# A change to a kernel

A Trainium2 kernel in raw Bass. Each change is traced through the code before it is run; then its result is given, and at the end why.

## The inputs

From the reference program:

~~~python
kernel_name = 'mk_flamingo_gated_d4_seqx_r4_87e1f9'
~~~

The reference program's inputs, by name, type and shape:

~~~text
x: float32 [2, 1024, 256]
ctx_1024: float32 [2, 77, 256]
mask_1x1xSxS2_ik0: int32 [1, 1, 1024, 77]
g_xattn: float32 [4]
g_ffn: float32 [4]
L0_xattn_Wq: float32 [256, 256]
L0_xattn_bq: float32 [256]
L0_xattn_Wk: float32 [256, 256]
L0_xattn_bk: float32 [256]
L0_xattn_Wv: float32 [256, 256]
L0_xattn_bv: float32 [256]
L0_xattn_Wo: float32 [256, 256]
L0_xattn_bo: float32 [256]
L0_ffn_gate_w: float32 [16, 256]
L0_ffn_Wg: float32 [16, 512, 256]
L0_ffn_Wu: float32 [16, 512, 256]
L0_ffn_Wd: float32 [16, 256, 512]
L0_ffn_Ws_g: float32 [512, 256]
L0_ffn_Ws_u: float32 [512, 256]
L0_ffn_Ws_d: float32 [256, 512]
L1_xattn_Wq: float32 [64, 256]
L1_xattn_bq: float32 [64]
L1_xattn_Wk: float32 [64, 256]
L1_xattn_bk: float32 [64]
L1_xattn_Wv: float32 [256, 256]
L1_xattn_bv: float32 [256]
L1_ffn_w1: float32 [1024, 256]
L1_ffn_conv_w: float32 [1024, 1, 3]
L1_ffn_conv_b: float32 [1024]
L1_ffn_w2: float32 [256, 1024]
L2_xattn_W: float32 [256, 256]
L2_xattn_b: float32 [256]
L2_ffn_w_up: float32 [1024, 256]
L2_ffn_w_down: float32 [256, 1024]
L3_xattn_w_q: float32 [256, 256]
L3_xattn_w_k: float32 [256, 256]
L3_xattn_w_v: float32 [256, 256]
L3_xattn_w_o: float32 [256, 256]
L3_ffn_wg: float32 [8, 256]
L3_ffn_w1: float32 [8, 512, 256]
L3_ffn_w3: float32 [8, 512, 256]
L3_ffn_w2: float32 [8, 256, 512]
~~~

## The kernel

This version passes the check below. Parts that the changes do not touch are left out, as marked.

~~~python
from contextlib import ExitStack
import numpy as np
import concourse.bass as bass
from concourse import mybir
F32 = mybir.dt.float32
F32R = mybir.dt.float32r
BF16 = mybir.dt.bfloat16
F16 = mybir.dt.float16
I32 = mybir.dt.int32
U32 = mybir.dt.uint32
ALU = mybir.AluOpType
ACT = mybir.ActivationFunctionType
AX = mybir.AxisListType
P = 128
B, S, D = 2, 1024, 256
# ... lines 16 to 25 left out
class Steps:
# ... lines 27 to 31 left out
    def last(self):
        return self.base + self.n
# ... lines 34 to 176 left out
class Rows:
# ... lines 178 to 181 left out
    def moments(self, dve, g):
        nv, st = self.K.nv, self.K.st
        lo, hi = self.groups[g]
        t = slice(lo, hi)
        v = Steps(self.s_vec, 7 * g)
        v.did(dve.tensor_tensor(nv[:, 0, t], st[:, t, 1], st[:, t, 4], ALU.add))
        v.did(dve.tensor_tensor(nv[:, 1, t], st[:, t, 1], st[:, t, 4], ALU.subtract))
        v.did(dve.tensor_tensor(nv[:, 2, t], st[:, t, 2], st[:, t, 5], ALU.add))
        dve.wait_ge(self.s_vec, v.last())
        v.did(dve.tensor_scalar(nv[:, 3, t], nv[:, 0, t], 0.5, None, ALU.mult))
        v.did(dve.tensor_tensor(nv[:, 4, t], nv[:, 1, t], nv[:, 1, t], ALU.mult))
        dve.wait_ge(self.s_vec, v.last())
        v.did(dve.scalar_tensor_tensor(nv[:, 5, t], nv[:, 4, t], D / 4.0, nv[:, 2, t], ALU.mult, ALU.add))
        dve.wait_ge(self.s_vec, v.last())
        v.did(dve.tensor_scalar(nv[:, 6, t], nv[:, 5, t], 1.0 / D, LN_EPS, ALU.mult, ALU.add))
# ... lines 197 to 217 left out
def multihead(nc, ctx, K, tag, layer, wq, wk, wv, wo, k_in, v_in, q_in, rest_in, bq=None, bk=None, bvc=None, bo=None,
# ... lines 219 to 230 left out
    with ExitStack() as c:
# ... lines 232 to 261 left out
        with nc.Block() as block:
# ... lines 263 to 278 left out
            def _(pe):
# ... lines 280 to 305 left out
                def scores(n):
# ... lines 307 to 321 left out
                def turn(n, which):
                    pe.wait_ge(p_ready, n + 1)
                    for r in which:
# ... lines 325 to 327 left out
                        elif n:
# ... lines 329 to 334 left out
                def values(n):
                    if n:
                        pe.wait_ge(on_ready, n)
                    for r, (lo, hi) in enumerate(rounds):
                        pe.wait_ge(pt_sb, 3 * n + r + 1)
                        for part in range(lo, hi):
                            w, h = rows[part], head0[part]
                            m = pe.matmul(ps[:, 6, h * HV:(h + 3) * HV], pT[0:w, n % 2, part, :],
                                          vblk[0:w, n // TB, part, :, :].rearrange("p j c -> p (j c)"),
                                          start=(part == 0), stop=(part == NC - 1), skip_group_check=True)
                    m.then_inc(o_ready, 1)
# ... lines 346 to 374 left out
                scores(0)
                pe.wait_ge(s_kt, KT)
                queries(0, 1, (4, 5))
                scores(1)
# ... lines 379 to 389 left out
                for n in range(NT):
# ... lines 391 to 396 left out
                    elif n + 2 < NT:
                        scores(n + 2)
# ... lines 399 to 407 left out
                    if n == TB - 2:
                        pe.wait_ge(s_kblk, KBLK + KT)
                        pe.wait_ge(q_sb, 8)
                        scores(n + 2)
                    values(n)
# ... lines 413 to 421 left out
            def _(act):
# ... lines 423 to 434 left out
                def exps(n):
                    act.wait_ge(p_in, n + 1)
                    if n >= 2:
                        act.wait_ge(pt_ps, 3 * (n - 1))
                    act.activation(pr[:, n % 2, :], sm[:, n % 2, :], ACT.Exp).then_inc(p_ready, 1)
# ... lines 440 to 460 left out
                exps(0)
# ... lines 462 to 466 left out
                for n in range(NT):
                    if n + 1 < NT:
                        exps(n + 1)
# ... lines 470 to 500 left out
            def _(dve):
# ... lines 502 to 506 left out
                def front(n):
                    dve.wait_ge(s_ready, n + 1)
                    if n >= 2:
                        dve.wait_ge(p_ready, n - 1)
                    sc = ps[:, 0:4, 0:G4].rearrange("p g (h k) -> p g h k", h=4)
                    smt = sm[:, n % 2, :].rearrange("p (g h k) -> p g h k", g=4, h=4)
                    mxt = mx[:, n % 2, :].rearrange("p (g h) -> p g h", g=4)
                    dve.tensor_reduce(mxt, sc, AX.X, ALU.max).then_inc(sh_step, 1)
                    dve.wait_ge(sh_step, n + 1)
                    dve.tensor_tensor(smt, sc, mxt.unsqueeze(3).broadcast_to([P, 4, 4, L]),
                                      ALU.subtract).then_inc(p_in, 1)
                    dve.wait_ge(p_in, n + 1)
                    dve.sem_inc(s_used, 1)
# ... lines 520 to 545 left out
                if first:
                    own_columns()
                    for g in range(4):
# ... lines 549 to 552 left out
                        norm.moments(dve, g)
# ... lines 554 to 563 left out
                else:
                    own_columns()
                    norm.moments(dve, 0)
                    norm.moments(dve, 1)
# ... lines 568 to 579 left out
                front(0)
# ... lines 581 to 583 left out
                front(1)
# ... lines 585 to 592 left out
                for n in range(NT):
                    if n + 2 < NT:
                        front(n + 2)
# ... lines 596 to 605 left out
class AlignSide:
# ... lines 607 to 644 left out
    def first_moments(self, dve):
        dve.wait_ge(self.stat, TB)
        self.norm.moments(dve, 0)
# ... lines 648 to 671 left out
    def scores(self, pe, g, bank):
        b = 4 * g // TB
        for i in range(4):
            t = 4 * g + i
            for k in range(KT):
                m = pe.matmul(self.K.ps[:, bank, i * L:(i + 1) * L], self.K.xnT[:, k, t * P:(t + 1) * P],
                              self.a[:, k, b * L:(b + 1) * L], start=(k == 0), stop=(k == KT - 1))
        return m
    def first_scores(self, pe):
        pe.wait_ge(self.s_copied, 2)
        self.scores(pe, 0, 0)
class TernaryWeights:
    F = 1024
    FT = F // P
    def __init__(self, K, ins, raw, tu, wv, part, sems):
        self.K, self.tu, self.wv, self.part = K, tu, wv, part
        self.loaded, self.s_part, self.s_set, self.s_sum = sems
# ... lines 689 to 693 left out
        self.steps = Steps(self.s_set)
# ... lines 695 to 701 left out
    def sum_end(self, dve):
        dve.wait_ge(self.s_part, 8)
        for n in range(2):
            self.steps.did(dve.tensor_reduce(self.wv[:, 0, n:n + 1], self.part[:, n, :], AX.X, ALU.add))
    def total(self, pe, bank):
        pe.wait_ge(self.s_set, 2)
        pe.matmul(self.K.ps[:, bank, 0:2], self.K.ones[:, :], self.wv[:, 0, :], start=True, stop=True).then_inc(self.s_sum, 1)
    def limits(self, dve, bank):
        dve.wait_ge(self.s_sum, 1)
        for row, sign in ((1, 1.0), (2, -1.0)):
            self.steps.did(dve.tensor_scalar(self.wv[:, row, :], self.K.ps[:, bank, 0:2], sign * 0.5 / (self.F * D), None, ALU.mult))
    def signs(self, dve, n, q, wneg, cols):
        s = self.steps
        dve.wait_ge(self.s_set, 4)
        s.did(dve.tensor_scalar(wneg, self.raw[n][:, cols], self.wv[:, 2, n:n + 1], None, ALU.is_lt))
        dve.wait_ge(self.s_set, s.last())
        s.did(dve.scalar_tensor_tensor(q[:, :, :].rearrange("p k f -> p (k f)")[:, cols], self.raw[n][:, cols],
                                       self.wv[:, 1, n:n + 1], wneg, ALU.is_gt, ALU.subtract))
def align_and_ternary(nc, ctx, K, tag, side, tw, layer, prefetch):
    F, FT, W = tw.F, tw.FT, 512
    NG = B * S // W
    ps = K.ps
    with ExitStack() as c:
        sm = sbuf(nc, c, tag + "sm", [P, NG, 4, L])
        pT = sbuf(nc, c, tag + "pT", [L, 2, W])
        table = sbuf(nc, c, tag + "table", [P, 2])
        av = sbuf(nc, c, tag + "av", [P, NG, 4, 4])
        td = sbuf(nc, c, tag + "td", [P, FT, D], F32R)
        xh = sbuf(nc, c, tag + "xh", [P, KT, B * S], F32R)
        xl = sbuf(nc, c, tag + "xl", [P, KT, B * S], F32R)
        h = sbuf(nc, c, tag + "h", [P, 4, W])
        hh = [sbuf(nc, c, tag + f"hh{i}", [P, FT, W], F32R) for i in range(2)]
        hl = [sbuf(nc, c, tag + f"hl{i}", [P, FT, W], F32R) for i in range(2)]
        sq = [K.xnT[:, i // 2, (i % 2) * W:(i % 2 + 1) * W] for i in range(3)]
        vec = sbuf(nc, c, tag + "vec", [P, NG, 5, 4])
        spread = sbuf(nc, c, tag + "spread", [P, 2, 2, NT])
        total = tw.raw[0][:, 0:2 * W].rearrange("p (i w) -> p i w", i=2)
        (a_tr, a_turned, a_ps, a_used, a_mx, a_in, a_p, a_sum, a_fac, a_tp, a_tb, a_y, a_x, a_st) = semaphores(
            nc, c, tag + "a_", "tr turned ps used mx in p sum fac tp tb y x st")
        (n_vec, n_pow, n_scale, rows, x_ps, x_hi, x_lo, u_ps, h_sb, h_hi, h_lo, hh_dve, h_sq, added, q_ps, vstep, rms, v_rdy,
         y_ps, x_done) = semaphores(
            nc, c, tag, "vec pow scale rows x_ps x_hi x_lo u_ps h_sb h_hi h_lo hh_dve h_sq added q_ps vstep rms v_rdy y_ps xd")
# ... lines 744 to 750 stand in the diff
        def on_act(n):
            return n % 2 == 0 if n < FT else n % 4 != 3
        def rounded_by_act(n):
            return sum(on_act(m) for m in range(n))
        def rounded_by_dve(n):
            return n - rounded_by_act(n)
        with nc.Block() as block:
            @block.sync
            def _(sp):
                sp.wait_ge(tw.s_set, 20)
                for dst, src, sem in prefetch:
                    sp.dma_start(dst, src).then_inc(sem, 16)
            @block.tensor
            def _(pe):
                def turn(u, sem):
                    for t in (2 * u, 2 * u + 1):
                        for k in range(KT):
                            m = pe.transpose(ps[:, 6 + u % 2, (2 * k + t % 2) * P:(2 * k + t % 2 + 1) * P],
                                             K.xn[:, t, k * P:(k + 1) * P], K.ident[:, :])
                    m.then_inc(sem, 1)
                def turn_a(u):
                    if u >= 6:
                        pe.wait_ge(side.by_pool, 2 * u - 2)
                    elif u >= 4:
# ... lines 775 to 801 stand in the diff
                    m.then_inc(a_tp, 1)
                def values(g):
                    pe.wait_ge(a_tb, g + 1)
                    for u in range(2):
                        n = 2 * g + u
                        if n >= 2:
                            pe.wait_ge(a_x, n - 1)
                        for j in range(2):
                            m = pe.matmul(ps[:, 4 + n % 2, j * D:(j + 1) * D], pT[:, g % 2, (2 * u + j) * P:(2 * u + j + 1) * P],
                                          K.ctx_nat[:, g * W // S, :], start=True, stop=True)
                        m.then_inc(a_y, 1)
# ... lines 813 to 828 stand in the diff
                        pe.wait_ge(h_sb, n - 2)
                        pe.wait_ge(h_hi, rounded_by_act(n - 2))
                    for k in range(KT):
                        for part_n, xs in enumerate((xh, xl)):
                            m = pe.matmul(ps[:, n % 3, :], tw.tu[:, k, f * P:(f + 1) * P], xs[:, k, g * W:(g + 1) * W],
                                          start=(k == 0 and part_n == 0), stop=(k == KT - 1 and part_n == 1))
                    m.then_inc(u_ps, 1)
                def squares(g):
                    pe.wait_ge(added, g * (FT - 1) + FT - 1)
                    if g:
                        pe.wait_ge(vstep, 3 * (g - 1) + 1)
                    else:
                        pe.wait_ge(a_tb, NG)
                    for j in range(4):
                        m = pe.matmul(ps[:, 3, 4 * g + j:4 * g + j + 1], total[:, g % 2, j * P:(j + 1) * P], K.ones[:, 0:1],
                                      start=(j == 0), stop=(j == 3), skip_group_check=True)
                    m.then_inc(q_ps, 1)
                def down(g, i):
                    n = 4 * g + i
                    if n == 0:
                        pe.wait_ge(tw.s_set, 20)
                    if i == 0:
                        pe.wait_ge(h_lo, g * FT + FT)
                    if n < 2:
                        pe.wait_ge(a_x, 7 + n)
                    elif n < 6:
                        pe.wait_ge(x_done, n - 1)
                    elif n < 8:
                        pe.wait_ge(x_lo, n + 1)
                    else:
                        pe.wait_ge(x_done, n - 3)
                    for f in range(FT):
                        for m_n, hs in enumerate((hh[g % 2], hl[g % 2])):
                            m = pe.matmul(ps[:, out_bank(n), 0:D], hs[:, f, i * P:(i + 1) * P], td[:, f, :],
                                          start=(f == 0 and m_n == 0), stop=(f == FT - 1 and m_n == 1))
                    m.then_inc(y_ps, 1)
                turn_a(2)
                turn_p(0)
                values(0)
# ... lines 868 to 894 stand in the diff
                        if g == 1 and f == 0:
                            turn_p(3)
                        if g == 1 and f == 1:
                            values(3)
                        if f == 3:
                            squares(g - 1)
                        if f in DOWN:
                            down(g - 1, DOWN.index(f))
                        if g < 3 and f == 4:
                            turn_x(2 * g + 2)
                            turn_x(2 * g + 3)
                down(NG - 1, 0)
                down(NG - 1, 1)
                squares(NG - 1)
                down(NG - 1, 2)
                down(NG - 1, 3)
            @block.scalar
            def _(act):
                def copy_a(u):
                    act.wait_ge(a_tr, u - 1)
                    act.activation(K.xnT[:, :, 2 * u * P:(2 * u + 2) * P],
                                   ps[:, 6 + u % 2, :].rearrange("p (k c) -> p k c", k=KT), ACT.Copy).then_inc(a_turned, 1)
                def exps(g):
                    act.wait_ge(a_in, g + 1)
                    act.activation(sm[:, g, :, :], sm[:, g, :, :], ACT.Exp).then_inc(a_p, 1)
                def copy_p(g):
                    act.wait_ge(a_tp, g + 1)
                    if g >= 2:
                        act.wait_ge(a_y, 2 * (g - 1))
                    act.activation(pT[:, g % 2, :], ps[0:L, 3, :], ACT.Copy).then_inc(a_tb, 1)
                def rows_x(g):
                    act.wait_ge(n_scale, 5 * g + 5)
                    for t in range(4 * g, 4 * g + 4):
                        act.activation(K.xn[:, t, :], K.x[:, t, :], ACT.Identity, bias=spread[:, 1, 1, t:t + 1],
                                       scale=spread[:, 1, 0, t:t + 1]).then_inc(rows, 1)
# ... lines 930 to 933 left out
                def hidden(g, f):
# ... lines 935 to 938 left out
                    act.activation(h[:, n % 4, :], ps[:, n % 3, :], ACT.Gelu).then_inc(h_sb, 1)
                    if on_act(n):
                        if g >= 2 and f == 0:
                            act.wait_ge(y_ps, 4 * (g - 1))
                        act.activation(hh[g % 2][:, f, :], ps[:, n % 3, :], ACT.Gelu).then_inc(h_hi, 1)
                    act.wait_ge(h_sb, n + 1)
                    if f == 0:
                        if g >= 2:
                            act.wait_ge(q_ps, g - 1)
                        act.activation(total[:, g % 2, :], h[:, n % 4, :], ACT.Square).then_inc(h_sq, 1)
                    else:
                        m = g * (FT - 1) + f - 1
                        if m >= 3:
                            act.wait_ge(added, m - 2)
                        act.activation(sq[m % 3], h[:, n % 4, :], ACT.Square).then_inc(h_sq, 1)
                act.activation(table[:, 0:1], K.ones[:, 0:1], ACT.Exp)
                exps(0)
                copy_a(2)
                copy_p(0)
# ... lines 958 to 985 stand in the diff
                for g in range(1, NG):
                    for f in range(FT):
                        hidden(g, f)
                        if g < 3 and f == 2:
                            rows_x(g + 1)
                        if g < 3 and f == 4:
                            high_part(2 * g + 2)
                            high_part(2 * g + 3)
            @block.gpsimd
            def _(pool):
                def spreads(g):
                    t = slice(4 * g, 4 * g + 4)
                    pool.wait_ge(n_vec, 8 * g + 8)
                    pool.tensor_tensor(spread[:, 1, :, t], spread[:, 0, :, t], K.powers[:, :, t], ALU.pow).then_inc(n_pow, 1)
                def add_square(g, f):
                    m = g * (FT - 1) + f - 1
                    pool.wait_ge(h_sq, g * FT + f + 1)
                    if f > 1:
                        pool.wait_ge(added, m)
                    pool.tensor_tensor(total[:, g % 2, :], total[:, g % 2, :], sq[m % 3], ALU.add).then_inc(added, 1)
                def root(g):
                    pool.wait_ge(vstep, 3 * g + 1)
                    pool.tensor_tensor(vec[:, g, 1, :], vec[:, g, 0, :], K.hpow[:, 0:4], ALU.pow).then_inc(rms, 1)
                side.norm.root(pool, 1)
                pool.wait_ge(side.norm.s_pow, 2)
                side.rows_on_pool(pool, TB + 4, TB + 6)
                spreads(0)
                side.rows_on_pool(pool, TB + 6, NT)
# ... lines 1014 to 1023 stand in the diff
            @block.vector
            def _(dve):
                def front(g):
                    sc = ps[:, SCORES[g], 0:4 * L].rearrange("p (i k) -> p i k", i=4)
                    b = g * W // S
                    if g:
                        dve.wait_ge(a_ps, g)
                    dve.tensor_tensor(sm[:, g, :, :], sc, side.cr[:, b * L:(b + 1) * L].unsqueeze(1).broadcast_to([P, 4, L]),
                                      ALU.add).then_inc(a_used, 1)
                    dve.wait_ge(a_used, g + 1)
                    dve.tensor_reduce(av[:, g, 0, :], sm[:, g, :, :], AX.X, ALU.max).then_inc(a_mx, 1)
                    dve.wait_ge(a_mx, g + 1)
                    dve.tensor_tensor(sm[:, g, :, :], sm[:, g, :, :], av[:, g, 0, :].unsqueeze(2).broadcast_to([P, 4, L]),
                                      ALU.subtract).then_inc(a_in, 1)
                fac = Steps(a_fac)
                def weigh(g):
                    dve.wait_ge(a_p, g + 1)
                    dve.tensor_reduce(av[:, g, 1, :], sm[:, g, :, :], AX.X, ALU.add).then_inc(a_sum, 1)
                    dve.wait_ge(a_sum, g + 1)
                    fac.did(dve.reciprocal(av[:, g, 2, :], av[:, g, 1, :]))
                    dve.wait_ge(a_fac, fac.last())
                    fac.did(dve.tensor_scalar(av[:, g, 3, :], av[:, g, 2, :], gate_a, None, ALU.mult))
                    dve.wait_ge(a_fac, fac.last())
                def attended(g, u):
                    n = 2 * g + u
                    dve.wait_ge(a_y, n + 1)
                    for j in range(2):
                        i = 2 * u + j
                        xt = K.x[:, 4 * g + i, :]
                        m = dve.scalar_tensor_tensor(xt, ps[:, 4 + n % 2, j * D:(j + 1) * D], av[:, g, 3, i:i + 1], xt,
                                                     ALU.mult, ALU.add)
                    m.then_inc(a_x, 1)
                    dve.wait_ge(a_x, n + 1)
                    for t in (2 * n, 2 * n + 1):
# ... lines 1058 to 1063 stand in the diff
                    t = slice(4 * g, 4 * g + 4)
                    dve.wait_ge(a_st, 4 * g + 4)
                    v = Steps(n_vec, 8 * g)
                    v.did(dve.tensor_tensor(nv[:, 0, t], st[:, t, 1], st[:, t, 4], ALU.add))
                    v.did(dve.tensor_tensor(nv[:, 1, t], st[:, t, 1], st[:, t, 4], ALU.subtract))
                    v.did(dve.tensor_tensor(nv[:, 2, t], st[:, t, 2], st[:, t, 5], ALU.add))
                    dve.wait_ge(n_vec, v.last())
                    v.did(dve.tensor_scalar(nv[:, 3, t], nv[:, 0, t], 0.5, None, ALU.mult))
                    v.did(dve.tensor_tensor(nv[:, 4, t], nv[:, 1, t], nv[:, 1, t], ALU.mult))
                    dve.wait_ge(n_vec, v.last())
                    v.did(dve.scalar_tensor_tensor(nv[:, 5, t], nv[:, 4, t], D / 4.0, nv[:, 2, t], ALU.mult, ALU.add))
                    dve.wait_ge(n_vec, v.last())
                    v.did(dve.tensor_scalar(spread[:, 0, 0, t], nv[:, 5, t], 1.0 / D, LN_EPS, ALU.mult, ALU.add))
                    v.did(dve.tensor_scalar(spread[:, 0, 1, t], nv[:, 5, t], 1.0 / D, None, ALU.mult))
                def scale_rows(g):
                    nv = K.nv
                    t = slice(4 * g, 4 * g + 4)
                    s = Steps(n_scale, 5 * g)
                    dve.wait_ge(n_pow, g + 1)
                    s.did(dve.tensor_tensor(nv[:, 0, t], spread[:, 1, 0, t], spread[:, 1, 1, t], ALU.mult))
                    dve.wait_ge(n_scale, s.last())
                    s.did(dve.tensor_scalar(nv[:, 1, t], nv[:, 0, t], 1e-8, None, ALU.add))
                    dve.wait_ge(n_scale, s.last())
                    s.did(dve.reciprocal(nv[:, 2, t], nv[:, 1, t]))
                    dve.wait_ge(n_scale, s.last())
                    s.did(dve.tensor_tensor(spread[:, 1, 0, t], nv[:, 2, t], spread[:, 1, 0, t], ALU.mult))
                    dve.wait_ge(n_scale, s.last())
                    s.did(dve.scalar_tensor_tensor(spread[:, 1, 1, t], nv[:, 3, t], -1.0, spread[:, 1, 0, t], ALU.mult, ALU.mult))
                def low_part(u):
                    dve.wait_ge(x_hi, u + 1)
                    hi = xh[:, :, 2 * u * P:(2 * u + 2) * P]
                    dve.tensor_tensor(xl[:, :, 2 * u * P:(2 * u + 2) * P],
                                      ps[:, 6 + u % 2, :].rearrange("p (k c) -> p k c", k=KT), hi.bitcast(F32),
                                      ALU.subtract).then_inc(x_lo, 1)
# ... lines 1098 to 1120 left out
                    dve.wait_ge(v_rdy, g + 1)
                def residual(g, i):
                    n = 4 * g + i
                    dve.wait_ge(y_ps, n + 1)
                    xt = K.x[:, n, :]
                    dve.scalar_tensor_tensor(xt, ps[:, out_bank(n), 0:D], vec[:, g, 4, i:i + 1], xt, ALU.mult,
                                             ALU.add).then_inc(x_done, 1)
                    dve.wait_ge(x_done, n + 1)
                    dve.bn_stats(K.st[:, n, :], xt)
                front(0)
                dve.wait_ge(side.stat, NT)
                side.norm.moments(dve, 1)
                weigh(0)
                down_signs(0)
                attended(0, 0)
                side.norm.shift(dve, 1)
                attended(0, 1)
                moments(0)
                down_signs(1)
# ... lines 1140 to 1174 stand in the diff
                        if g > 1 or f > 1:
                            split(g, f)
                        if g == 1 and f == 2:
                            moments(3)
                        if g == 2 and f == 1:
                            scale_rows(3)
                        if g < 3 and f == 4:
                            low_part(2 * g + 2)
                            low_part(2 * g + 3)
                        if f == 4:
                            root(g - 1)
                        if f == 5:
                            factors(g - 1)
                        if f >= 5:
                            residual(g - 1, f - 5)
                        if g >= 2 and f == 0:
                            residual(g - 2, 3)
                residual(NG - 2, 3)
                root(NG - 1)
                factors(NG - 1)
                for i in range(4):
                    residual(NG - 1, i)
class GateAhead:
# ... lines 1198 to 1218 left out
    def vector(self, dve, n):
        for g, (lo, hi) in enumerate(self.GROUPS[:4]):
            if n == hi:
                dve.wait_ge(self.stat, hi)
                self.norm.moments(dve, g)
# ... lines 1224 to 1229 left out
    def vector_end(self, dve):
        lo, hi = self.GROUPS[4]
        dve.wait_ge(self.stat, hi)
        self.norm.moments(dve, 4)
# ... lines 1234 to 1299 left out
class RouteAhead(GateAhead):
    def __init__(self, nc, ctx, K, tag, E, gw, gw_in, xn_dram, out_rows):
# ... lines 1302 to 1305 left out
        NTILE = self.NTILE
# ... lines 1307 to 1349 left out
class SigmoidAttention:
# ... lines 1351 to 1407 left out
    def scores(self, pe, g):
        K, b = self.K, g * 512 // S
        pe.wait_ge(self.turned, 2 * g + 2)
        if g >= 2:
            pe.wait_ge(self.s_z, g - 1)
        for k in range(KT):
            m = pe.matmul(K.ps[0:L, g % 2, :], self.a[:, k, b * L:(b + 1) * L], K.xnT[:, k, g * 512:(g + 1) * 512],
                          start=(k == 0), stop=(k == KT - 1))
        m.then_inc(self.s_ps, 1)
    def values(self, pe, g):
        b = g * 512 // S
        pe.wait_ge(self.s_z, g + 1)
        for u in range(2):
            n = 2 * g + u
            if n >= 2:
                pe.wait_ge(self.s_x, n - 1)
            for j in range(2):
                m = pe.matmul(self.K.ps[:, 2 + n % 2, j * D:(j + 1) * D],
                              self.zT[g % 2][:, (2 * u + j) * P:(2 * u + j + 1) * P], self.v[:, b, :], start=True, stop=True)
            m.then_inc(self.s_y, 1)
# ... lines 1428 to 1442 left out
class BitFfn:
# ... lines 1444 to 1446 left out
    def __init__(self, nc, ctx, K, tag, layer, ins, wneg, xd, act_s, side, tw, free):
        self.K, self.wneg, self.xd, self.act_s = K, wneg, xd, act_s
        self.side, self.tw, self.free = side, tw, free
# ... lines 1450 to 1471 left out
        (self.loaded, self.s_part, self.s_set, self.s_const, self.s_sum, self.stat, self.s_amax, self.s_max, self.s_xm, self.s_deq,
# ... lines 1473 to 1477 left out
        self.w_steps = Steps(self.s_set)
    def pair(self, k):
        return self.K.ps[:, 2 * k:2 * k + 2, :].rearrange("p a c -> p (a c)")
    def hidden(self, b, f):
        if b == 1 and f < 4:
            return self.K.xnT[:, f // 2, (f % 2) * S:(f % 2 + 1) * S]
        return self.act_s[:, f, :]
# ... lines 1485 to 1498 left out
    def total(self, pe, bank):
        pe.wait_ge(self.s_set, 2)
# ... lines 1501 to 1505 left out
    def thresholds(self, dve):
        s, wv = self.w_steps, self.wv
        dve.wait_ge(self.s_set, 3)
# ... lines 1509 to 1511 left out
    def negative(self, dve, n):
        dve.wait_ge(self.s_set, 6 + 2 * n)
        self.w_steps.did(dve.tensor_scalar(self.wneg, self.raw[:, n, :], self.wv[:, 3, n:n + 1], None, ALU.is_lt))
    def ternary(self, dve, n):
        dve.wait_ge(self.s_set, 7 + 2 * n)
# ... lines 1517 to 1519 left out
    def out_scale(self, dve):
        dve.wait_ge(self.s_set, 10)
        self.w_steps.did(dve.tensor_scalar(self.wv[:, 3, 1:2], self.wv[:, 1, 1:2], self.gate, None, ALU.mult))
    def moments(self, dve, g):
        dve.wait_ge(self.stat, self.GROUPS[g][1])
        self.norm.moments(dve, g)
# ... lines 1526 to 1528 left out
    def largest(self, dve, g):
# ... lines 1530 to 1533 left out
        dve.wait_ge(self.s_amax, s.last())
        s.did(dve.tensor_scalar(a[:, 1, :], a[:, 0, :], 1e-5, 1.0 / 127, ALU.max, ALU.mult))
        dve.wait_ge(self.s_amax, s.last())
# ... lines 1537 to 1561 left out
    def low_part(self, dve, u):
        dve.wait_ge(self.xh_sb, u + 1)
        hi = self.xh[:, :, 2 * u * P:(2 * u + 2) * P]
        dve.tensor_tensor(self.xl[:, :, 2 * u * P:(2 * u + 2) * P],
                          self.K.ps[:, self.bank(u), :].rearrange("p (k c) -> p k c", k=KT), hi.bitcast(F32),
                          ALU.subtract).then_inc(self.xl_sb, 1)
    def up(self, pe, n, free):
        b, f = n // self.FT, n % self.FT
        pe.wait_ge(*free)
        if n == 0:
            pe.wait_ge(self.s_set, 11)
        for hf in range(2):
            lo = b * S + hf * 512
            if f == 0:
                pe.wait_ge(self.xl_sb, 4 * b + 2 * hf + 2)
            for k in range(KT):
                for i, xs in enumerate((self.xh, self.xl)):
                    m = pe.matmul(self.K.ps[:, 2 * (n % 3) + hf, :], self.q1[:, k, f * P:(f + 1) * P], xs[:, k, lo:lo + 512],
                                  start=(k == 0 and i == 0), stop=(k == KT - 1 and i == 1))
        m.then_inc(self.h_ps, 1)
# ... lines 1582 to 1597 left out
    def silu(self, act, n):
        act.wait_ge(self.y_sb, n + 1)
        act.activation(self.hidden(n // self.FT, n % self.FT), self.yb[:, n % 2, :], ACT.Silu).then_inc(self.a_sb, 1)
    def turn(self, pe, b, i):
        if i == 0:
            pe.wait_ge(self.a_sb, 8 * b + 8)
        elif i == 1:
# ... lines 1605 to 1607 left out
        for f in range(self.FT):
            m = pe.transpose(self.K.ps[:, 2 + 2 * (i % 2) + f // 4, (f % 4) * P:(f % 4 + 1) * P],
                             self.hidden(b, f)[:, i * P:(i + 1) * P], self.K.ident[:, :])
# ... lines 1611 to 1621 left out
    def down(self, pe, b, i):
# ... lines 1623 to 1626 left out
        if n == TB + 1:
            pe.wait_ge(self.tw.s_set, 4)
# ... lines 1629 to 1632 left out
    def scale(self, dve, b, i):
# ... lines 1634 to 1637 left out
        dve.wait_ge(self.t_step, t.last())
        t.did(dve.tensor_scalar(tv[:, 1, n:n + 1], tv[:, 0, n:n + 1], 1e-5, 1.0 / 127, ALU.max, ALU.mult))
        dve.wait_ge(self.t_step, t.last())
# ... lines 1641 to 1664 left out
    def tensor(self, pe, sig):
# ... lines 1666 to 1668 left out
        self.up(pe, 0, (sig.s_z, 4))
        self.up(pe, 1, (sig.s_x, 8))
        self.up(pe, 2, (self.xl_sb, 4))
        for u in (4, 5):
            self.turn_rows(pe, u, (sig.turned, 8))
        self.up(pe, 3, (self.y_sb, 1))
        for n in range(4, FT + 2):
# ... lines 1676 to 1678 left out
            self.up(pe, n, (self.y_sb, n - 2))
        for b in range(B):
            if b:
                for n in range(FT + 4, 2 * FT):
                    self.up(pe, n, (self.u_sb, TB) if n == FT + 4 else (self.y_sb, n - 2))
                    if n == FT + 4:
                        pe.wait_ge(self.x_done, TB)
                        self.tw.total(pe, 7)
# ... lines 1687 to 1689 left out
            for i in range(TB):
# ... lines 1691 to 1694 left out
                if b == 0 and i >= TB - 2:
                    self.up(pe, FT + 2 + i - (TB - 2), (self.qf_sb, i + 1))
# ... lines 1697 to 1735 left out
    def vector(self, dve):
        FT = self.FT
        for n in range(FT + 1):
# ... lines 1739 to 1741 left out
            if n in (2, 3, 5, 6):
                self.low_part(dve, n + 2 if n < 4 else n + 1)
# ... lines 1744 to 1746 left out
        for b in range(B):
            if b:
                for n in range(FT + 3, 2 * FT):
                    self.taps(dve, n)
                    if n == FT + 4:
                        self.tw.limits(dve, 7)
                self.scale(dve, b, 0)
                self.scale(dve, b, 1)
            for i in range(TB):
# ... lines 1756 to 1759 left out
                if b == 0:
                    self.tw.sum_piece(dve, i // 4, i % 4)
                elif i < 4:
                    cols = slice(512 * i, 512 * (i + 1))
                    self.tw.signs(dve, 0, self.tw.tu, self.free[:, cols], cols)
            if b == 0:
                self.tw.sum_end(dve)
# ... lines 1767 to 1794 left out
def expert_choice_ffn(nc, ctx, K, tag, ahead, buf, layer, acc_dram, nxt, make_bit, make_side, next_weights, old, cleared):
    E, F = 16, 512
    CAP = S * 2 // E
    FT = F // P
    NS, FIRST = B * S // 256, 6
    W = 2 * P
# ... lines 1801 to 1804 left out
    with ExitStack() as c:
# ... lines 1806 to 1810 left out
        tw = sbuf(nc, c, tag + "tw", [B * E, CAP])
# ... lines 1812 to 1837 left out
        with nc.Block() as block:
# ... lines 1839 to 1942 left out
            def _(pe):
# ... lines 1944 to 1970 left out
                pe.transpose(ps[:, 6, 128:128 + B * E], tw[:, :], K.ident[0:B * E, 0:B * E]).then_inc(t_ps, 1)
# ... lines 1972 to 1993 left out
                pe.wait_ge(bit.s_set, 3)
# ... lines 1995 to 2003 left out
                nxt.scores(pe, 0)
                nxt.turn_rows(pe, 2)
                nxt.turn_rows(pe, 3)
                nxt.scores(pe, 1)
                nxt.values(pe, 0)
                nxt.turn_rows(pe, 4)
                nxt.turn_rows(pe, 5)
                nxt.scores(pe, 2)
                nxt.values(pe, 1)
                nxt.turn_rows(pe, 6)
                nxt.turn_rows(pe, 7)
                nxt.scores(pe, 3)
                nxt.values(pe, 2)
                nxt.values(pe, 3)
# ... lines 2018 to 2084 left out
            def _(dve):
# ... lines 2086 to 2089 left out
                def then(ins):
                    s.did(ins)
                    dve.wait_ge(smx, s.last())
# ... lines 2093 to 2108 left out
                def pick(step):
                    r, part = step // 3, step % 3
                    best = tw[:, 8 * r:8 * r + 8]
                    if part == 0:
                        then(dve.max(best, va[r % 2][:, :]))
                    elif part == 1:
# ... lines 2115 to 2117 left out
                def hidden(n, p):
                    dve.wait_ge(ge_sb, n + 2)
                    dve.wait_ge(u_ps, n + 1)
                    dve.wait_ge(y_ps, n + 1)
                    dve.tensor_tensor(hT[p][:, :, :].rearrange("p a c -> p (a c)"), ge[p][:, :],
                                      ps[:, 2:4, :].rearrange("p a c -> p (a c)"), ALU.mult).then_inc(h_sb, 1)
                step = 0
                for u in range(FIRST):
# ... lines 2126 to 2128 left out
                    hidden(u, u % 2)
# ... lines 2130 to 2142 left out
                for e in range(0, E, 2):
                    for p in range(2):
                        hidden(e + p + FIRST, p)
# ... lines 2146 to 2156 left out
                    elif e in (4, 8):
                        bit.negative(dve, e // 4 - 1)
                    elif e in (6, 10):
                        bit.ternary(dve, e // 4 - 1)
                    elif e == 12:
                        bit.out_scale(dve)
                def moments(q):
                    dve.wait_ge(acc_in[q], 16)
                    for t in range(4 * q, 4 * q + 4):
                        dve.bn_stats(K.st[:, t, :], K.x[:, t, :]).then_inc(nxt.stat, 1)
                    dve.wait_ge(nxt.stat, 4 * q + 4)
                    nxt.norm.moments(dve, q)
                def complete_shared(p):
# ... lines 2170 to 2177 left out
                    nxt.norm.moments(dve, 3 + p)
                hidden(LAST, 0)
                moments(0)
                hidden(LAST + 1, 1)
                nxt.norm.shift(dve, 0)
                moments(1)
                nxt.norm.shift(dve, 1)
                moments(2)
# ... lines 2186 to 2190 left out
                for g in range(4):
# ... lines 2192 to 2195 left out
                    bit.moments(dve, g)
# ... lines 2197 to 2199 left out
                for u in range(4):
                    bit.low_part(dve, u)
                bit.vector(dve)
    return side
def top2_ffn(nc, ctx, K, tag, ahead, layer, w1, w3, w2, n_up, w2_loads):
# ... lines 2205 to 2207 left out
    NTILE = ahead.NTILE
    xn_dram, out_rows = ahead.xn_dram, ahead.out_rows
    gate = K.gate[:, 1, layer:layer + 1]
    with ExitStack() as r:
# ... lines 2212 to 2245 left out
        with nc.Block() as block:
# ... lines 2247 to 2279 left out
            def _(pe):
# ... lines 2281 to 2305 left out
                def up(j, p, e, w, banks, done):
                    for i in range(KT):
                        m = pe.matmul(ps[:, banks[p], :], xsT[p][:, i * P:(i + 1) * P], w[:, e, i, :],
                                      start=(i == 0), stop=(i == KT - 1))
                    m.then_inc(done, 1)
# ... lines 2311 to 2323 left out
                def tile(j, p, before, there):
# ... lines 2325 to 2327 left out
                    up(j, p, e, w1, UP1, h1_ps)
# ... lines 2329 to 2331 left out
                    up(j, p, e, w3, UP3, up_ps)
# ... lines 2333 to 2356 left out
                last = tile(NTILE - 1, 0, expert_of, None)
                turn_hidden(NTILE - 1, 0)
                down(NTILE - 1, 0, last)
# ... lines 2360 to 2373 left out
            def _(dve):
                s = Steps(step)
                def then(ins):
                    s.did(ins)
                    dve.wait_ge(step, s.last())
# ... lines 2379 to 2442 left out
                def weigh(a):
                    return dve.tensor_tensor(in_w[:, :, :, a, :], hot[:, :, :, :], cells_of(part[:, a, :, :], NTILE), ALU.mult)
                weigh(0)
# ... lines 2446 to 2454 left out
                def hidden(j, p):
                    dve.wait_ge(silu, j + 3)
                    dve.wait_ge(up_ps, j + 1)
                    dve.wait_ge(ht_ps, j + 1)
                    dve.tensor_tensor(hid[p][:, :], s1[p][:, :], ps[:, UP3[p], :], ALU.mult).then_inc(h_sb, 1)
# ... lines 2460 to 2469 left out
                weigh(1)
                weigh(2).then_inc(w_rdy, 1)
                def tile(j, p, before, more):
                    if before:
                        copy_hidden(j - 1, 1 - p)
                    hidden(j, p)
# ... lines 2476 to 2491 left out
def flamingo(nc, ins, out):
    K = Core()
    with ExitStack() as ctx:
# ... lines 2495 to 2509 left out
        with ExitStack() as front:
            early = Weights(nc, front, ins)
# ... lines 2512 to 2515 left out
            choice = ChoiceBuffers(nc, front, ins, "b1_")
            gate1 = Weights(nc, front, ins)
            gw1 = gate1.rows("L0_ffn_gate_w")
            (gate1_in,) = semaphores(nc, front, "w1_", "gate")
            xn_dram = nc.dram_tensor("xn_rows_1", (B * S, D), F32, kind="Internal").ap()
            acc_dram = nc.dram_tensor("acc_rows_1", (B * S, D), F32, kind="Internal").ap()
            ahead = GateAhead(nc, front, K, "g1_", 16, gw1, (gate1_in, 16), xn_dram)
            lasting = len(_made)
            with ExitStack() as sub:
                k_in, v_in, q_in, rest_in = semaphores(nc, sub, "w0_", "k v q rest")
                keys, values, queries, rest = (Weights(nc, sub, ins) for _ in range(4))
                wk, bk = keys.rows("L0_xattn_Wk"), keys.same("L0_xattn_bk")
                wq, bq = queries.rows("L0_xattn_Wq"), queries.same("L0_xattn_bq")
                wv, wo = values.rows("L0_xattn_Wv"), rest.rows("L0_xattn_Wo")
                bv, bo = rest.same("L0_xattn_bv"), rest.repeated("L0_xattn_bo")
                load(nc, ctx, K, ins, (keys.loads, k_in), (values.loads, v_in), (queries.loads, q_in), (rest.loads, rest_in))
# ... lines 2532 to 2535 left out
            with ExitStack() as sub:
# ... lines 2537 to 2541 left out
                tw = TernaryWeights(K, ins, K.room[:, :, :].rearrange("p (n a) c -> p n (a c)", n=2), tu, tw_vec, part5, side_sems[12:16])
# ... lines 2543 to 2545 left out
                def make_bit(c, wneg, xd, act_s, side, free):
                    return BitFfn(nc, c, K, "f3_", 1, ins, wneg, xd, act_s, side, tw, free)
                side = expert_choice_ffn(nc, sub, K, "f1_", ahead, choice, 0, acc_dram, sigmoid, make_bit, make_side, tw, old, cleared)
# ... lines 2549 to 2554 left out
        with turned_rows, ExitStack() as sub:
            align_and_ternary(nc, sub, K, "f5_", side, tw, 2, w6_loads)
# ... lines 2557 to 2614 left out
~~~

## The check

Each version is built for the chip and then run in the instruction-level simulator with its race detector on. The run must end, and the outputs must be finite and agree with the reference within bounds. A version can fail by a data race, a semaphore race, a deadlock, NaN or inf, wrong values, a read of memory that it has not written, or a refusal by the build. The simulator fills memory that was never written with NaN and refuses most reads of bytes that still belong to an earlier tile.

## Change 1, to the kernel above

~~~diff
--- before.py
+++ after.py
@@ -744,7 +744,7 @@
         gate_a = K.gate[:, 0, layer:layer + 1]
         gate_f = K.gate[:, 1, layer:layer + 1]
         DOWN = (2, 4, 6, 7)
-        SCORES = (0, 1, 3, 3)
+        SCORES = (0, 1, 2, 0)
         free = tw.raw[0][:, 2 * W:3 * W]
         def out_bank(n):
             return 4 + n % 4 if n >= 4 else 4 + n % 2
@@ -775,27 +775,17 @@
                         pe.wait_ge(side.norm.by_act, 2 * u - 6)
                     else:
                         pe.wait_ge(side.by_pool, 2 * u + 2)
-                    if u == 4:
-                        pe.wait_ge(a_turned, 1)
-                    elif u == 5:
-                        pe.wait_ge(x_lo, 2)
-                    elif u == 6:
-                        pe.wait_ge(x_lo, 1)
-                    elif u == 7:
-                        pe.wait_ge(a_turned, 4)
+                    if u >= 4:
+                        pe.wait_ge(a_turned, u - 3)
                     turn(u, a_tr)
                 def scores(g):
                     pe.wait_ge(a_turned, 2 * g)
-                    if g == 2:
-                        pe.wait_ge(a_tb, 2)
-                    elif g == 3:
-                        pe.wait_ge(a_used, 3)
+                    if g == 3:
+                        pe.wait_ge(a_used, 1)
                     side.scores(pe, g, SCORES[g]).then_inc(a_ps, 1)
                 def turn_p(g):
                     pe.wait_ge(a_p, g + 1)
-                    if g == 2:
-                        pe.wait_ge(a_used, NG)
-                    elif g:
+                    if g:
                         pe.wait_ge(a_tb, g)
                     for i in range(4):
                         m = pe.transpose(ps[0:L, 3, i * P:(i + 1) * P], sm[:, g, i, :], K.ident[:, :])
@@ -813,16 +803,14 @@
                 def turn_x(u):
                     pe.wait_ge(rows, 2 * u + 2)
                     if u < 2:
-                        pe.wait_ge(a_turned, 3 - u)
-                    elif u < 4:
-                        pe.wait_ge(a_turned, 3 + u)
+                        pe.wait_ge(a_turned, 5 + u)
                     else:
                         pe.wait_ge(x_lo, u - 1)
                     turn(u, x_ps)
                 def up(g, f):
                     n = g * FT + f
-                    if n < 2:
-                        pe.wait_ge(a_used, n + 1)
+                    if n == 0:
+                        pe.wait_ge(a_used, NG)
                     if f == 0:
                         pe.wait_ge(x_lo, 2 * g + 2)
                     if n >= 3:
@@ -868,27 +856,27 @@
                 turn_a(3)
                 scores(1)
                 turn_a(4)
+                turn_a(5)
+                turn_p(1)
+                values(1)
+                scores(2)
+                turn_a(6)
+                turn_a(7)
+                scores(3)
                 turn_x(0)
-                turn_p(1)
                 turn_x(1)
-                values(1)
+                turn_p(2)
                 up(0, 0)
-                turn_a(5)
                 up(0, 1)
-                scores(2)
+                values(2)
                 up(0, 2)
-                turn_a(6)
                 up(0, 3)
-                turn_a(7)
                 up(0, 4)
-                scores(3)
-                up(0, 5)
                 turn_x(2)
                 turn_x(3)
+                up(0, 5)
                 up(0, 6)
-                turn_p(2)
                 up(0, 7)
-                values(2)
                 for g in range(1, NG):
                     for f in range(FT):
                         up(g, f)
@@ -958,28 +946,28 @@
                 copy_a(3)
                 act.wait_ge(side.norm.s_shift, 1)
                 side.norm.on_act(act, TB, TB + 4)
-                rows_x(0)
                 copy_a(4)
+                copy_a(5)
                 exps(1)
                 copy_p(1)
+                rows_x(0)
+                copy_a(6)
+                copy_a(7)
+                exps(2)
+                exps(3)
                 act.activation(table[:, 1:2], K.ones[:, 0:1], ACT.Gelu)
                 high_part(0)
                 high_part(1)
+                copy_p(2)
                 hidden(0, 0)
-                copy_a(5)
                 hidden(0, 1)
+                rows_x(1)
                 hidden(0, 2)
-                copy_a(6)
-                copy_a(7)
-                rows_x(1)
                 hidden(0, 3)
                 hidden(0, 4)
-                exps(2)
-                exps(3)
-                hidden(0, 5)
                 high_part(2)
                 high_part(3)
-                copy_p(2)
+                hidden(0, 5)
                 hidden(0, 6)
                 hidden(0, 7)
                 copy_p(3)
@@ -1014,10 +1002,12 @@
                 for g in range(NG):
                     for f in range(1, FT):
                         add_square(g, f)
-                        if g == 0 and f == 2:
+                        if g == 0 and f == 1:
                             spreads(1)
-                        if g in (1, 2) and f == 1:
-                            spreads(g + 1)
+                        if g == 0 and f == 6:
+                            spreads(2)
+                        if g == 2 and f == 1:
+                            spreads(3)
                         if g and f == 4:
                             root(g - 1)
                 root(NG - 1)
@@ -1058,6 +1048,8 @@
                         dve.bn_stats(K.st[:, t, :], K.x[:, t, :]).then_inc(a_st, 1)
                 def down_signs(i):
                     cols = slice(W * i, W * (i + 1))
+                    if i:
+                        dve.wait_ge(tw.s_set, tw.steps.last())
                     tw.signs(dve, 1, td, free, cols)
                 def moments(g):
                     nv, st = K.nv, K.st
@@ -1140,35 +1132,35 @@
                 scale_rows(0)
                 front(1)
                 weigh(1)
-                low_part(0)
-                low_part(1)
                 attended(1, 0)
                 attended(1, 1)
                 moments(1)
+                front(2)
+                front(3)
+                low_part(0)
+                low_part(1)
+                scale_rows(1)
+                weigh(2)
+                down_signs(2)
                 split(0, 0)
-                down_signs(2)
-                scale_rows(1)
+                down_signs(3)
                 split(0, 1)
-                front(2)
+                weigh(3)
                 split(0, 2)
-                down_signs(3)
+                attended(2, 0)
                 split(0, 3)
-                front(3)
+                attended(2, 1)
                 split(0, 4)
                 low_part(2)
                 low_part(3)
+                moments(2)
                 split(0, 5)
-                weigh(2)
-                weigh(3)
                 split(0, 6)
-                attended(2, 0)
                 split(0, 7)
-                attended(2, 1)
                 split(1, 0)
-                moments(2)
+                scale_rows(2)
                 attended(3, 0)
                 split(1, 1)
-                scale_rows(2)
                 attended(3, 1)
                 for g in range(1, NG):
                     for f in range(FT):
~~~

### Trace

1. The hunks, in order.
   - `SCORES` goes from (0,1,3,3) to (0,1,2,0).
   - `turn_a` for u=4..7 now waits `a_turned` u-3 (banks 6/7). `scores(3)` waits `a_used` 1, and `scores(2)` loses its `a_tb` wait. `turn_p(g)` waits `a_tb` g.
   - `turn_x(0)`, `turn_x(1)` wait `a_turned` 5 and 6, and `turn_x(2)`, `turn_x(3)` wait `x_lo` 1 and 2. `up(0,0)` waits `a_used` 4.
   - The PE and ACT sequences are reordered.
   - Pool moves `spreads(1)` to f=1, `spreads(2)` to g=0 f=6 and `spreads(3)` to g=2 f=1.
   - `down_signs(i)` gains a wait on `s_set`.
   - The DVE sequence is reordered.

2. Banks 0, 1, 2. Can `scores(3)` overwrite bank 0 before `front(0)` has read it? The only PSUM read of `front(0)` is the `tensor_tensor` with `.then_inc(a_used, 1)`, and `a_used` 1 is waited. `scores(2)` is the first writer of bank 2 in this block; the next writer is `up(0,2)`. `up(0,0)` waits `a_used` 4, so all four fronts have read their banks before `up(0,0)`, `up(0,1)` and `up(0,2)` write banks 0, 1, 2. Later ups wait `h_sb` n-2 and `h_hi`, as before. The removed n=1 wait is covered by the stronger wait at n=0 on the same queue.

3. Bank 3. Scores no longer use it. The sequence is `turn_p(0)`, copy_p(0) (`a_tb` 1), `turn_p(1)` waiting 1, `turn_p(2)` waiting 2, `turn_p(3)` waiting 3. `squares(0)` still waits `a_tb` NG=4, so `copy_p(3)` has finished reading. No overlap remains there.

4. Banks 6 and 7. `copy_a(2)`..`copy_a(7)` raise `a_turned` to 1..6.
   - `turn_a(4)` waits 1 (copy 2, bank 6), `turn_a(5)` waits 2, `turn_a(6)` waits 3 and `turn_a(7)` waits 4. Each is the copy two turns back, in the same bank.
   - `turn_x(0)` waits 5 = copy_a(6), and `turn_x(1)` waits 6 = copy_a(7).
   - `turn_x(2)` waits `x_lo` 1, which is `low_part(0)`. That waited `x_hi` 1, so ACT and DVE have both read.
   - `scores(2)` needs `a_turned` 4 and `scores(3)` needs 6, matching tiles 8..11 and 12..15.

5. Banks 4 and 5. `values(2)` has n=4,5 and waits `a_x` 3 and 4, that is `attended(1,0)` and `attended(1,1)`. `values(3)` waits 5 and 6. `down(0,0)` waits `a_x` 7. Nothing was loosened.

6. Does the first stretch deadlock?
   - PE runs `turn_a(4)`, `turn_a(5)`, then `turn_p(1)`, needing `a_p` 2. ACT reaches `exps(1)` after `copy_a(4)` and `copy_a(5)`, both already fed; its `a_in` 2 comes from `front(1)`, which needs only `a_ps` 1 from `scores(1)`.
   - ACT `rows_x(0)` needs `n_scale` 5 from `scale_rows(0)`, issued before `front(1)`; its `n_pow` 1 comes from Pool's `spreads(0)` after `moments(0)`.
   - PE runs `scores(2)`, `turn_a(6)`, `turn_a(7)` and `scores(3)`, needing copies 6 and 7, which follow `rows_x(0)` on ACT. DVE then runs `front(2)`, `front(3)`, and ACT `exps(2)`, `exps(3)`.
   - `turn_x(0)` and `turn_x(1)` need `rows` 2 and 4, present by then. High parts and low parts follow.

7. The tightest loop is `scale_rows(1)`, placed on DVE before `split(0,0)`. It waits `n_pow` 2, now raised after `add_square(0,1)`, which waits `h_sq` 2, hence `hidden(0,1)`. Does that need anything behind `scale_rows(1)` on DVE? `hidden(0,0)` and `hidden(0,1)` need `up(0,0)` and `up(0,1)`, which need `x_lo` 2 and `a_used` 4. Both come from instructions before `scale_rows(1)`. `copy_p(2)` ahead of `hidden(0,0)` needs `turn_p(2)`, and that needs `a_p` 3 and `a_tb` 2. `spreads(1)` itself needs `n_vec` 16 from `moments(1)`, also earlier. ACT's `rows_x(1)` stands after `hidden(0,1)`. Had `spreads(1)` stayed at f=2 it would need `hidden(0,2)`, behind `rows_x(1)`; it was moved to f=1.

8. Middle stretch. `attended(2,0)` needs `values(2)`, issued after `up(0,1)`, with `a_tb` 3 from `copy_p(2)` before `hidden(0,0)`. `turn_x(2)` and `turn_x(3)` come after `up(0,4)` and need `rows` 8 from `rows_x(1)`. ACT `high_part(2)` follows `hidden(0,4)`; DVE `low_part(2)` follows `split(0,4)`. `hidden(0,4)` rotates `h` through four slots; its reuse wait is left out, but a wait for `split(0,0)` would be met, since that split precedes everything blocked.

9. Pool at f=6. `spreads(2)` waits `n_vec` 24 from `moments(2)`, after `low_part(3)`. That needs `hidden(0,4)`, whose printed Pool wait is m=3, `added` 1. `add_square(0,6)` needs `h_sq` 7, `hidden(0,6)`, needing `added` 3. Both are ahead of `spreads(2)`. `hidden(1,1)` has m=7 and waits `added` 5, also ahead. `scale_rows(2)` after `split(1,0)` then gets `n_pow` 3. `spreads(3)` keeps its place, with `moments(3)` earlier at g=1 f=2.

10. Tail of the handover. `copy_p(3)` after `hidden(0,7)` needs `turn_p(3)`, issued after `up(1,0)`. That needs `x_lo` 4 and `h_sb` 6, both available. `values(3)` after `up(1,1)` needs `h_sb` 7 and `a_tb` 4. `attended(3,0)` and `attended(3,1)` follow, and `down(0,0)` gets `a_x` 7, `h_lo` 8 and `s_set` 20.

11. SBUF reuse.
    - `pT[0]` for g=2 waits `a_y` 2, and `pT[1]` for g=3 waits `a_y` 4.
    - `sq[0..2]` lie in `xnT` columns 0..1023, read last by `scores(1)`. PE completes matmuls in program order per the Trainium skill's TensorE page, and ACT waits for a later `u_ps`.
    - `rows_x(1)` overwrites `xn` tiles 4..7. `turn_a(2)` and `turn_a(3)` read them, and ACT waited `a_tr` 1 and 2.
    - `rows_x(2)` writes tiles 8..11, after `turn_a(4)` and `turn_a(5)` were waited.
    - `nv` for tiles 8..11 is rewritten by `moments(2)`, long after `by_act` 4 passed through PE to `a_y`.

12. The added `s_set` wait. The count before `down_signs(1)` is 2 sums + 2 limits + 8 for the four `tu` pieces + 2 = 14, all from earlier DVE instructions, so it cannot stall. It orders the rewrite of `free` after its reader. The total still reaches 20, which the prefetch and `down(0,0)` wait on.

13. Forecast. No fault turned up. The riskiest access is the write of bank 0 by `scores(3)` and then `up(0,0)`, closed by `a_used` 1 and `a_used` NG. The riskiest wait is `scale_rows(1)` on `n_pow` 2, closed by `spreads(1)` at f=1. The bodies of `split`, `high_part` and the start of `hidden` are left out; they are unchanged and their order by index is kept. A pass is expected.

Verdict before the run: it passes the check (chance of passing: 88 in 100).

### Result

The version passed the check. It also gave the right result on a Trainium2 chip.

## Why change 1 passed

A near version failed with a data race:

~~~text
RaceCondition: Single-core race (core 0)
WRITE(room_1) without proper synchronization with prior op READ(room_1) which is DVE instruction #724, but this WRITE is only synchronized with DVE instructions through #723.
[cut]
~~~

From that version to this one:

~~~diff
--- before.py
+++ after.py
@@ -1049,4 +1049,6 @@
                 def down_signs(i):
                     cols = slice(W * i, W * (i + 1))
+                    if i:
+                        dve.wait_ge(tw.s_set, tw.steps.last())
                     tw.signs(dve, 1, td, free, cols)
                 def moments(g):
~~~

The place most likely to break is the scratch `free = tw.raw[0][:, 2 * W:3 * W]`. Each `down_signs(i)` writes it in the first instruction of `signs` and reads it in the second. Inside `signs`, `dve.wait_ge(self.s_set, s.last())` covers only the write, and the opening `wait_ge(self.s_set, 4)` is long met.

The reordering leaves only `split(0, 0)` between `down_signs(2)` and `down_signs(3)`. In the kernel before, `scale_rows(1)` stood after `down_signs(2)`. Its waits on `n_scale` for its own later DVE results also covered the earlier read. Pairs 0/1 and 1/2 still have such waits between them, in `attended` and `moments`.

The added `dve.wait_ge(tw.s_set, tw.steps.last())` waits for the preceding read, at counts 14, 16 and 18.

The near version lacks exactly those two lines. Its message has a write to `room_1` ordered only through DVE #723 while the read is #724. That fits the waited write and the unwaited read of `down_signs(2)`, likely met by the write of `down_signs(3)`; the message does not name the call.

The deciding rule comes from the message: a DVE write after a DVE read of the same bytes needs a wait or an explicit drain that covers the reader. The near version on a chip: not run.

The trace in hindsight. The forecast was right. Step 12 decided it: the count of 14 (2 + 2 + 8 + 2) and the total of 20 recount correctly, and it says the wait orders the rewrite of `free` after its reader. It does not say that `scale_rows(1)` had done this for pieces 2 and 3, and step 13 ranks bank 0 and `n_pow` as riskier. One statement is false: step 1 says that Pool moves `spreads(3)` to g=2 f=1, but the old code, `if g in (1, 2) and f == 1: spreads(g + 1)`, already issued it there, as step 9 rightly says. Nothing in the forecast rests on it. Steps 8 and 13 rest partly on the left-out bodies of `split`, `high_part` and the start of `hidden`. The pass settles those doubts for the checker, and the stated chip run gave the right result.

To carry over. When DVE calls that share one scratch buffer are reordered, check which wait between two calls covers the last read of the scratch. It may sit in an unrelated call that the change moves away.
